# A change to a kernel

A Trainium2 kernel in raw Bass. Each change is traced through the code before it is run; then its result is given, and at the end why.

## The inputs

From the reference program:

~~~python
kernel_name = 'mk_hybrid_d1_jaxref_r8_07c625'
~~~

The reference program's inputs, by name, type and shape:

~~~text
L0_attn_a_x: float32 [16, 256, 128]
L0_attn_a_wq: float32 [128, 128]
L0_attn_a_wk: float32 [128, 128]
L0_attn_a_wv: float32 [128, 128]
L0_attn_b_w_q: float32 [16, 64, 128]
L0_attn_b_w_k: float32 [16, 64, 128]
L0_attn_b_w_v: float32 [16, 64, 128]
L0_attn_b_w_o: float32 [1024, 128]
L0_ffn_W1: float32 [8, 128, 512]
L0_ffn_b1: float32 [8, 512]
L0_ffn_W2: float32 [8, 512, 128]
L0_ffn_b2: float32 [8, 128]
L0_ffn_Wr: float32 [128, 8]
L0_ffn_br: float32 [8]
~~~

## The kernel

This version passes the check below. Parts that the changes do not touch are left out, as marked.

~~~python
from contextlib import ExitStack
import numpy as np
import concourse.bass as bass
from concourse import mybir
F32 = mybir.dt.float32
F32R = mybir.dt.float32r
BF16 = mybir.dt.bfloat16
I32 = mybir.dt.int32
ALU = mybir.AluOpType
ACT = mybir.ActivationFunctionType
AX = mybir.AxisListType
P = 128
NB, M, D = 16, 256, 128
TPB = M // P
NT = NB * TPB
H, DK = 16, 64
NPAIR = H // 2
E, F = 8, 512
FC = F // P
GROUPS = 2
GBS = (7, 9, 8, 8)
GB0 = tuple(k % GROUPS * GBS[k - k % GROUPS] for k in range(4))
GTS = tuple(n * TPB for n in GBS)
GT0 = tuple(n * TPB for n in GB0)
NJS = tuple(n + E - 1 for n in GTS)
NJ0 = tuple(k % GROUPS * NJS[k - k % GROUPS] for k in range(4))
GT, NJ = max(GTS), max(NJS)
NL = NJS[0] + NJS[1]
DI = D + 1
NONE = NT * P
W1W = F + FC
W2W = FC * D + D
RING = 4
EPS = 1e-5
SCALE_A = float(1.0 / np.sqrt(np.float32(D)))
SCALE_B = float(1.0 / np.sqrt(np.float32(DK)))
MASKED, HIGHEST = -3.0e38, 3.4e38
LENT = NL - 4 - NJS[0]
XCHUNKS = ((0, 4), (4, None))
C_ID, C_UP, C_ONE = 0, P, 2 * P
C_ZERO, C_MASK = 3 * P, 4 * P
C_E8 = 5 * P
C_SCAN = C_E8 + E
C_TILE = C_SCAN + E * sum(GTS)
C_W = C_TILE + NJ * E
def one_pass(ap):
    return ap.bitcast(F32R)
def ds(i, n=1):
    return bass.ds(i, n)
def fixed(v):
    return isinstance(v, int)
def wait(eng, sem, value):
    if not fixed(value) or value > 0:
        eng.wait_ge(sem, value)
def peeled(body, first, last, n=2):
    for s in range(first, last):
        body(s, s % n)
QUADS = NPAIR // 2
S_BANKS, T_BANK, QK_BANK, OUT_BANK, V_BANK = (0, 1, 2, 3), 4, 5, 6, 7
ONCE_BANK = S_BANKS[1]
def x_bank(s):
    return T_BANK if fixed(s) and s == 0 else ONCE_BANK
def expert_steps(step, first=0, beside=None):
    for s in range(first, NL + 5):
        step(s, s % RING)
        if beside is not None and NL - 1 <= s < NL + 3:
            beside(s - (NL - 1))
def batches(k):
    return NB * (k // GROUPS) + GB0[k] + GBS[k]
def has(b, n=NB):
    return not fixed(b) or 0 <= b < n
def build(nc, ids, x, wqk_a, wv_a, rope, w_q, w_k, wv_b, w_o, W1, b1t, W2, b2, Wr, br, cst, out):
    ctx = ExitStack()
    with ctx:
        def sb(name, shape, dt=F32):
            return ctx.enter_context(nc.sbuf_tensor(name, shape, dt))
        def sem(name):
            return ctx.enter_context(nc.semaphore(name))
        xs_dram = [nc.dram_tensor(f"xs_dram{k}", [P * NJS[k], DI], F32, kind="Internal").ap() for k in range(4)]
        yt_dram = [nc.dram_tensor(f"yt_dram{k}", [NONE + P * NJ, D], F32, kind="Internal").ap() for k in range(4)]
        X = sb("X", [P, NT, D])
        idle = sb("idle", [P, 512], BF16)
        CST = sb("CST", [P, C_W])
# ... lines 84 to 88 left out
        WQK = sb("WQK", [P, 4, D])
        WVA = sb("WVA", [P, D])
        ROPE = sb("ROPE", [P, 2, 2 * M])
        WQKh, WQKl = (sb(n, [P, 2, H * DK]) for n in ("WQKh", "WQKl"))
        WVBh, WVBl = (sb(n, [P, H * DK]) for n in ("WVBh", "WVBl"))
        WO = sb("WO", [P, NPAIR, D])
        W1S = sb("W1S", [P, E, W1W])
        W2S = sb("W2S", [P, E, W2W])
        WRS = sb("WRS", [P, E])
        BRS = sb("BRS", [P, E])
        LN = {}
# ... lines 100 to 107 left out
        TOK = sb("TOK", [P, NT, DI])
        XY = sb("XY", [P, NL, DI])
# ... lines 110 to 127 left out
        WQKB = yT[:, 0].rearrange("p a m -> p (a m)").rearrange("p (a c) -> p a c", a=2)
        WVB = pb.rearrange("p a b -> p (a b)")[:, 0:H * DK]
        yflat = yT.rearrange("p a b m -> p (a b m)")
        w2b2 = yflat[:, 0:RING * W2W].rearrange("p (r w) -> p r w", r=RING)
        hT = yflat[:, RING * W2W:RING * W2W + 2 * F].rearrange("p (a c t) -> p a c t", a=2, c=FC)
        fT = sb("fT", [P, 2, M])
        LG = sb("LG", [P, NT, E])
        GATE = sb("GATE", [P, NT])
        IDS = sb("IDS", [P, NT + NJ], I32)
        POS = sb("POS", [P, NT], I32)
        TE = sb("TE", [P, NL], I32)
        r_mx = sb("r_mx", [P, GT])
        r_sh = sb("r_sh", [P, GT, E])
        r_ex = sb("r_ex", [P, GT, E])
# ... lines 142 to 160 left out
        PS = ctx.enter_context(nc.psum_tensor("PS", [P, 8, 512], F32))
# ... lines 162 to 164 left out
        s_castb, s_half, s_zero, s_idle = sem("consts_cast"), sem("half_set"), sem("zeros_set"), sem("idle_set")
# ... lines 166 to 168 left out
             "out_ps", "x"))
        r_xT_ps, r_xT, r_lg_ps, r_lg = (sem("r_" + n) for n in ("xT_ps", "xT", "lg_ps", "lg"))
        s_nbF = sem("lnF_shift")
        r_step, r_exp, r_pre_ps = (sem("r_" + n) for n in ("step", "exp", "pre_ps"))
        scattered = [sem(f"scattered{k}") for k in range(4)]
        gathered = [sem(f"gathered{k}") for k in range(4)]
        last_gathered = [sem(f"last_gathered{q}") for q in range(4)]
        s_ids = sem("numbers_in")
        xs_in = [[sem(f"xs_in{k}_{c}") for c in range(len(XCHUNKS))] for k in range(4)]
        returned, lent_returned = [sem(f"returned{k}") for k in range(4)], sem("lent_returned")
        f_in, f_xT_ps, f_xT, f_w, f_h_ps, f_gelu, f_y_ps, f_y = (
            sem("f_" + n) for n in ("in", "xT_ps", "xT", "w", "h_ps", "gelu", "y_ps", "y"))
        b_wh, b_wl = (sem(n) for n in ("b_wh", "b_wl"))
        b_comb, b_xT_ps, b_xT, b_xl, b_v_ps, b_v, b_out_ps, b_x = (
            sem("b_" + n) for n in ("comb", "xT_ps", "xT", "xl", "v_ps", "v", "out_ps", "x"))
        b_qk_ps, b_qk, b_s_ps, b_nb, b_exp, b_rinv, b_p, b_pT_ps, b_pT, b_av, b_y = (
            sem("b_h" + n) for n in ("qk_ps", "qk", "s_ps", "nb", "exp", "rinv", "p", "pT_ps", "pT", "av", "y"))
        dve_waited, pool_waited = sem("dve_waited"), sem("pool_waited")
        x_done, s_out = sem("x_done"), sem("out_stored")
        block = ctx.enter_context(nc.Block())
        @block.sync
        def _(sp):
            xv = x.rearrange("b (t p) d -> p (b t) d", p=P)
            ov = out.rearrange("b (t p) d -> p (b t) d", p=P)
            def store(q0, q1):
                for q in range(q0, q1):
                    sp.wait_ge(x_done, q + 1)
                    sp.dma_start(ov[:, 4 * q:4 * q + 4, :], X[:, 4 * q:4 * q + 4, :]).then_inc(s_out, 16)
            sp.dma_start(X[:, 0:4, :], xv[:, 0:4, :]).then_inc(s_x0, 16)
            sp.dma_start(CST[:, :], cst).then_inc(s_cst, 16)
            sp.dma_start(IDS[:, :], ids).then_inc(s_ids, 16)
            sp.dma_start(WQK[:, :, :], wqk_a).then_inc(s_wa, 16)
            sp.dma_start(ROPE[:, :, :], rope).then_inc(s_wa, 16)
            sp.dma_start(X[:, 4:8, :], xv[:, 4:8, :]).then_inc(s_x1, 16)
            sp.dma_start(WVA[:, :], wv_a).then_inc(s_wa, 16)
            sp.dma_start(WRS[:, :], Wr).then_inc(s_wr, 16)
            sp.dma_start(BRS[:, :], br.rearrange("(a e) -> a e", a=1).to_broadcast([P, E])).then_inc(s_wr, 16)
            sp.dma_start(X[:, 8:NT, :], xv[:, 8:NT, :]).then_inc(s_x2, 16)
            sp.wait_ge(s_zero, 3)
            for k in range(4):
                sp.dma_start(xs_dram[k].rearrange("(p j) d -> p j d", p=P), XY[:, 0:NJS[k], :]).then_inc(s_xs0, 16)
            sp.dma_start(W1S[:, :, 0:F], W1.rearrange("e d f -> d e f")).then_inc(s_w1, 16)
            sp.dma_start(W1S[:, :, F:W1W], b1t).then_inc(s_w1, 16)
            for c in range(FC):
                sp.dma_start(W2S[:, :, c * D:(c + 1) * D],
                             W2[:, c * P:(c + 1) * P, :].rearrange("e p d -> p e d")).then_inc(s_w2, 16)
            sp.dma_start(W2S[:, :, FC * D:W2W], b2.rearrange("(a e) d -> a e d", a=1).to_broadcast([P, E, D])
                         ).then_inc(s_w2, 16)
            sp.dma_start(WQKB[:, 0, :], w_q).then_inc(s_wb, 16)
            sp.dma_start(WQKB[:, 1, :], w_k).then_inc(s_wb, 16)
            sp.dma_start(WVB, wv_b).then_inc(s_wb, 16)
            sp.dma_start(WO[:, :, :], w_o.rearrange("(a p) d -> p a d", p=P)).then_inc(s_wb, 16)
            for k in range(4):
                xsv = xs_dram[k].rearrange("(p j) d -> p j d", p=P)
                sp.wait_ge(scattered[k], 16 * GTS[k])
                for c, (j0, j1) in enumerate(XCHUNKS):
                    j1 = NJS[k] if j1 is None else j1
                    sp.dma_start(XY[:, NJ0[k] + j0:NJ0[k] + j1, :], xsv[:, j0:j1, :]).then_inc(xs_in[k][c], 16)
                if k % 2 == 1:
                    for kk in (k - 1, k):
                        if kk == 3:
                            store(0, GTS[2] // 4)
                        sp.wait_ge(returned[kk], 16 * (NJS[kk] - (LENT if kk == 1 else 0)))
                        if kk == 1:
                            sp.wait_ge(lent_returned, 16 * LENT)
                        t0, gt = GT0[kk], GTS[kk]
                        ytv = yt_dram[kk][t0 * P:(t0 + gt) * P, :].rearrange("(t p) d -> p t d", p=P)
                        for q in range(2) if kk == 3 else (0,):
                            a, b = (4 * q, 4 * q + 4) if kk == 3 else (0, gt)
                            sp.dma_start(TOK[:, t0 + a:t0 + b, 0:D], ytv[:, a:b, :]).then_inc(
                                last_gathered[q] if kk == 3 else gathered[kk], 16)
            store(GTS[2] // 4, GTS[2] // 4 + 2)
            sp.wait_ge(s_out, 8 * 16)
        @block.gpsimd
        def _(pool):
            nc.gpsimd.memset(XY[:, 0:NJ, 0:D], 0.0).then_inc(s_zero, 1)
            pool.wait_ge(s_ids, 16)
            nc.gpsimd.tensor_copy(XY[:, 0:NJ, D].bitcast(I32), IDS[:, NT:NT + NJ]).then_inc(s_zero, 1)
            nc.gpsimd.tensor_copy(TOK[:, :, D].bitcast(I32), IDS[:, 0:NT]).then_inc(s_zero, 1)
            pool.wait_ge(s_half, 1)
            def rstd(ln, n, slot):
                pool.wait_ge(ln["s_var"], n + 1)
                nc.gpsimd.tensor_tensor(ln["rstd"][:, slot, :], ln["var"][:, slot, :], half[:, :],
                                        ALU.pow).then_inc(ln["s_rstd"], 1)
            def scatter(k, t):
                tile = GT0[k] + t
                nc.gpsimd.indirect_dma_start(
                    out=xs_dram[k], out_offset=bass.IndirectOffsetOnAxis(ap=POS[:, tile:tile + 1], axis=0),
                    in_=TOK[:, tile, :], in_offset=None).then_inc(scattered[k], 16)
            def before_scatters(k):
                pool.wait_ge(r_step, STEPS * (k + 1))
                pool.wait_ge(LN["F"]["s_out"], batches(k))
                pool.wait_ge(s_xs0, 64)
            def give_back(k):
                for j in range(NJS[k]):
                    if k == 1 and j == LENT:
                        attn_b(0, 0)
                    tile = NJ0[k] + j
                    pool.wait_ge(f_y, NL * (k // GROUPS) + tile + 1)
                    nc.gpsimd.indirect_dma_start(
                        out=yt_dram[k],
                        out_offset=bass.IndirectOffsetOnAxis(ap=XY[:, tile, D:DI].bitcast(I32), axis=0),
                        in_=XY[:, tile, 0:D], in_offset=None).then_inc(
                            lent_returned if k == 1 and j < LENT else returned[k], 16)
            def attn_a(s, u):
                if has(s - 4):
                    rstd(LN["F"], s - 4, u)
                if has(s):
                    rstd(LN["A"], s, u)
                b = s - 1
                if has(b):
                    pool.wait_ge(a_qks, b + 1)
                    wait(pool, a_rope, b)
                    if fixed(b) and b == 0:
                        pool.wait_ge(s_wa, 48)
                    nc.gpsimd.tensor_tensor(rot[:, 1, :], qks[:, :], ROPE[:, 1, :], ALU.mult).then_inc(a_sin, 1)
            peeled(attn_a, 0, ROUTE0_AT - 1)
            attn_a(ROUTE0_AT - 1, (ROUTE0_AT - 1) % 2)
# ... lines 287 to 294 left out
            for t in range(GTS[1]):
                pool.wait_ge(f_in, SCATTER_PACE[0][t])
                scatter(1, t)
            def attn_b(s, u, more=None):
                hb, fb, gb, v = s - 1, s - 2, s - 3, (u + 1) % 2
                for q in range(QUADS):
                    b, t = (hb, q - 1) if q >= 1 else (fb, QUADS - 1)
                    for i in range(4):
                        if has(b):
                            pool.wait_ge(b_rinv, b * H + (4 * t + i + 1))
                            pool.sem_inc(pool_waited)
                            nc.gpsimd.tensor_scalar(pb[:, i, 0:P], pb[:, i, 0:P], rib[:, i, 0:1], 1.0,
                                                    ALU.mult, ALU.mult)
                            nc.gpsimd.tensor_scalar(pb[:, i, P:3 * P], pb[:, i, P:3 * P],
                                                    rib[:, i, 1:2], 1.0, ALU.mult, ALU.mult).then_inc(b_p, 1)
                        if more is not None:
                            more(4 * q + i)
                    if q == 1 and has(s):
                        rstd(LN["B"], s, u)
                    if q == 3 and has(fb):
                        rstd(LN["F"], fb + NB, u)
            def scatter2(h):
                if h == 0:
                    before_scatters(2)
                for t in range(GTS[2] * h // H, GTS[2] * (h + 1) // H):
                    scatter(2, t)
# ... lines 321 to 326 left out
            for t in range(GTS[3]):
                pool.wait_ge(f_in, NL + SCATTER_PACE[1][t])
                scatter(3, t)
            give_back(2)
            give_back(3)
        @block.scalar
        def _(act):
            def router_copy(n, slot, bank):
                act.wait_ge(r_xT_ps, n + 1)
                wait(act, r_lg_ps, n - 1)
                nc.scalar.copy(fT[:, slot, :], PS[:, bank, 0:M]).then_inc(r_xT, 1)
            def attn_a(s, u, beside=None):
                v = (u + 1) % 2
                b = s - 1
                if has(b):
                    act.wait_ge(a_xT_ps, b + 1)
                    wait(act, a_v_ps, b - 1)
                    nc.scalar.copy(xnT[:, v, :], PS[:, 4, 0:M]).then_inc(a_xT, 1)
                b = s - 5
                if has(b):
                    router_copy(b, v, 7)
                b = s - 3
                if has(b):
                    act.wait_ge(a_pT_ps, b + 1)
                    wait(act, a_out_ps, b - 1)
                    nc.scalar.copy(pTa[:, v, :, :], PS[:, 3, :].rearrange("p (t m) -> p t m", t=TPB)).then_inc(a_pT, 1)
                b = s - 1
                if has(b):
                    act.wait_ge(a_qk_ps, b + 1)
                    wait(act, a_sin, b)
                    nc.scalar.copy(qks[:, :], PS[:, 1, :]).then_inc(a_qks, 1)
                if beside is not None:
                    beside()
                b = s - 4
                if has(b):
                    act.wait_ge(s_nbF, b + 1)
                    for i in range(TPB):
                        last = nc.scalar.activation(TOK[:, TPB * b + i, 0:D], X[:, ds(TPB * b + i), :], ACT.Identity,
                                                    bias=nbF[:, u, i:i + 1], scale=LN["F"]["rstd"][:, u, i:i + 1])
                    last.then_inc(LN["F"]["s_out"], 1)
                b = s - 2
                if has(b):
                    act.wait_ge(a_nb, b + 1)
                    wait(act, a_pT_ps, b - 1)
                    wait(act, a_rinv, b - 1)
                    for i in range(TPB):
                        last = nc.scalar.activation(pa[:, u, i, :], PS[:, 2, i * M:(i + 1) * M], ACT.Exp,
                                                    bias=nba[:, u, i:i + 1], scale=SCALE_A,
                                                    accum_out=rsa[:, u, i:i + 1])
                    last.then_inc(a_exp, 1)
                b = s - 1
                if has(b):
                    act.wait_ge(a_v_ps, b + 1)
                    wait(act, a_out_ps, b - 1)
                    nc.scalar.copy(va[:, v, :, :], PS[:, 5, 0:TPB * D].rearrange("p (t d) -> p t d", t=TPB)).then_inc(a_v, 1)
            def route(k):
                act.wait_ge(r_step, STEPS * k + SHIFT_STEP)
                nc.scalar.activation(r_ex[:, 0:GTS[k], :], r_sh[:, 0:GTS[k], :], ACT.Exp).then_inc(r_exp, 1)
            def load_table(function):
                nc.scalar.activation(unread[:, :], half[:, :], function)
            def experts(layer):
                n0 = NL * layer
                def ring(j):
                    return n0 if fixed(j) and j < 2 else n0 + (j - 1)
                def step(s, u):
                    w, v = u % 2, (u + 1) % 2
                    j = s - 2
                    if has(j, NL):
                        act.wait_ge(f_xT_ps, n0 + (j + 1))
                        wait(act, f_h_ps, ring(j))
                        nc.scalar.copy(xsT[:, w, :], PS[:, 2 + w, 0:P]).then_inc(f_xT, 1)
                    j = s - 3
                    if has(j, NL):
                        act.wait_ge(f_h_ps, n0 + (j + 1))
                        wait(act, f_y_ps, ring(j))
                        for c in range(FC):
                            last = nc.scalar.activation(hT[:, v, c, :], PS[:, v, c * P:(c + 1) * P], ACT.Gelu,
                                                        bias=w1b1[:, v, F + c:F + c + 1])
                        last.then_inc(f_gelu, 1)
                route(GROUPS * layer + 1)
                load_table(ACT.Gelu)
                expert_steps(step, 0, first_quarter if layer == 0 else None)
            def first_quarter(i):
                attn_b(0, 0, i, i + 1)
            def weight_parts(q):
                if q == 0:
                    act.wait_ge(s_wb, 64)
                c = slice(q % 2 * 512, q % 2 * 512 + 512)
                nc.scalar.copy(one_pass(WQKh[:, q // 2, c]), WQKB[:, q // 2, c]).then_inc(b_wh, 1)
            def attn_b(s, u, q0=0, q1=QUADS):
                hb, fb, gb, v = s - 1, s - 2, s - 3, (u + 1) % 2
                def exp(b, hh):
                    cnt = b * H + hh
                    act.wait_ge(b_nb, cnt + 1)
                    wait(act, b_pT_ps, cnt - 3)
                    wait(act, b_rinv, cnt - 3)
                    r, bank = hh % 4, S_BANKS[hh % 4]
                    nc.scalar.activation(pb[:, r, 0:P], PS[:, bank, 0:P], ACT.Exp, bias=nbb[:, r, 0:1],
                                         scale=-1.0, accum_out=rsb[:, r, 0:1])
                    nc.scalar.activation(pb[:, r, P:3 * P], PS[:, bank, P:3 * P], ACT.Exp,
                                         bias=nbb[:, r, 1:2], scale=-1.0,
                                         accum_out=rsb[:, r, 1:2]).then_inc(b_exp, 1)
                def qk_copy(n, i):
                    act.wait_ge(b_qk_ps, n + 1)
                    wait(act, b_s_ps, n - 1)
                    nc.scalar.copy(qk[:, i, :, :].rearrange("p a m -> p (a m)"), PS[:, QK_BANK, :]).then_inc(b_qk, 1)
                def y_copy(b, pair, bank):
                    act.wait_ge(b_av, b * NPAIR + (pair + 1))
                    if pair == 0:
                        wait(act, b_out_ps, b - 1)
                    nc.scalar.copy(yT[:, v if b is hb else u, pair, :], PS[:, bank, 0:M]).then_inc(b_y, 1)
                for q in range(q0, q1):
                    n = hb * NPAIR + 2 * q
                    b, t = (hb, q - 1) if q >= 1 else (fb, QUADS - 1)
                    if has(b):
                        exp(b, 4 * t)
                        exp(b, 4 * t + 1)
                    if has(hb):
                        qk_copy(n, 0)
                    if has(b):
                        exp(b, 4 * t + 2)
                    if has(hb):
                        qk_copy(n + 1, 1)
                    if q == 1 and has(gb):
                        router_copy(gb + NB, v, ONCE_BANK)
                    if q == 3 and has(s):
                        act.wait_ge(b_xT_ps, s + 1)
                        nc.scalar.copy(one_pass(xh[:, u, :]), PS[:, x_bank(s), 0:M]).then_inc(b_xT, 1)
                    if has(hb):
                        act.wait_ge(b_v_ps, hb * QUADS + (q + 1))
                        nc.scalar.copy(vb[:, v, :, q * M:(q + 1) * M],
                                       PS[:, V_BANK, :].rearrange("p (t c) -> p t c", t=TPB)).then_inc(b_v, 1)
                    if has(b):
                        exp(b, 4 * t + 3)
                    bb, pair = (hb, 2 * q - 3) if q >= 2 else (fb, 2 * q + 5)
                    if has(bb):
                        y_copy(bb, pair, QK_BANK)
                    if has(b):
                        y_copy(b, 2 * t, T_BANK)
# ... lines 466 to 474 left out
            attn_b(ROUTE2_AT - 1, (ROUTE2_AT - 1) % 2)
            attn_b(ROUTE2_AT, ROUTE2_AT % 2, 0, 1)
            route(2)
            attn_b(ROUTE2_AT, ROUTE2_AT % 2, 1, QUADS)
            peeled(attn_b, ROUTE2_AT + 1, 19)
            experts(1)
            act.wait_ge(returned[3], 16 * NJS[3])
            ytv = yt_dram[3][GT0[3] * P:NONE, :].rearrange("(t p) d -> p t d", p=P)
            for q in range(2, GTS[3] // 4):
                nc.scalar.dma_start(TOK[:, GT0[3] + 4 * q:GT0[3] + 4 * q + 4, 0:D], ytv[:, 4 * q:4 * q + 4, :]).then_inc(
                    last_gathered[q], 16)
            ov = out.rearrange("b (t p) d -> p (b t) d", p=P)
            for q in range(GTS[2] // 4 + 2, 8):
                act.wait_ge(x_done, q + 1)
                nc.scalar.dma_start(ov[:, 4 * q:4 * q + 4, :], X[:, 4 * q:4 * q + 4, :]).then_inc(s_out, 16)
        @block.vector
        def _(dve):
            nc.vector.memset(idle[:, :], 0.0).then_inc(s_idle, 1)
            nc.vector.memset(half[:, :], -0.5).then_inc(s_half, 1)
            def bn_stats(ln, n, tile, slot):
                dve.sem_inc(dve_waited)
                for i in range(TPB):
                    last = nc.vector.bn_stats(ln["stats"][:, slot, i, :], X[:, ds(tile + i), :])
                last.then_inc(ln["s_stats"], 1)
            def bn_aggr(ln, n, slot):
                dve.wait_ge(ln["s_stats"], n + 1)
                dve.sem_inc(dve_waited)
                for i in range(TPB):
                    last = nc.vector.bn_aggr(ln["mv"][:, slot, i, :], ln["stats"][:, slot, i, :])
                last.then_inc(ln["s_mv"], 1)
            def norm_var(ln, n, slot):
                dve.wait_ge(ln["s_mv"], n + 1)
                nc.vector.tensor_scalar(ln["var"][:, slot, :], ln["mv"][:, slot, :, 1], EPS, None,
                                        ALU.add).then_inc(ln["s_var"], 1)
            def norm_stats(ln, n, tile, slot):
                bn_stats(ln, n, tile, slot)
                bn_aggr(ln, n, slot)
                norm_var(ln, n, slot)
            def norm_apply(ln, n, tile, slot):
                dve.wait_ge(ln["s_rstd"], n + 1)
                for i in range(TPB):
                    to = TOK[:, tile + i, 0:D] if ln is LN["F"] else ln["out"][:, slot, i, :]
                    last = nc.vector.tensor_scalar(to, X[:, ds(tile + i), :],
                                                   ln["mv"][:, slot, i, 0:1], ln["rstd"][:, slot, i:i + 1],
                                                   ALU.subtract, ALU.mult)
                last.then_inc(ln["s_out"], 1)
            def logits(n, tile, bank):
                dve.wait_ge(r_lg_ps, n + 1)
                nc.vector.tensor_tensor(LG[:, ds(tile, TPB), :],
                                        PS[:, bank, M:M + TPB * E].rearrange("p (t e) -> p t e", t=TPB),
                                        BRS[:, None, :].to_broadcast([P, TPB, E]), ALU.add).then_inc(r_lg, 1)
            def attn_a(s, u, parts=()):
                v = (u + 1) % 2
                def part():
                    for _ in parts:
                        return
# ... lines 531 to 546 left out
                if has(b):
                    dve.wait_ge(a_exp, b + 1)
                    nc.vector.reciprocal(ria[:, v, :], rsa[:, v, :]).then_inc(a_rinv, 1)
                f = s - 4
                if has(s):
# ... lines 552 to 562 left out
                if has(f):
                    wait(dve, LN["F"]["s_out"], f - 1)
                    norm_var(LN["F"], f, u)
                part()
# ... lines 567 to 572 left out
                if has(b):
# ... lines 574 to 576 left out
                    wait(dve, a_rope, b)
                    nc.vector.tensor_tensor(rot[:, 0, :], PS[:, 0, :], ROPE[:, 0, :], ALU.mult).then_inc(a_rot, 1)
                part()
                if has(f):
                    dve.wait_ge(LN["F"]["s_rstd"], f + 1)
                    nc.vector.scalar_tensor_tensor(out=nbF[:, u, :], in0=LN["F"]["mv"][:, u, :, 0], scalar=-1.0,
                                                   in1=LN["F"]["rstd"][:, u, :], op0=ALU.mult,
                                                   op1=ALU.mult).then_inc(s_nbF, 1)
                part()
                b = s - 2
# ... lines 587 to 598 left out
                if has(b):
                    dve.wait_ge(a_max, b + 1)
                    nc.vector.tensor_scalar(nba[:, u, :], mxa[:, u, :], -SCALE_A, None, ALU.mult).then_inc(a_nb, 1)
                part()
                if has(s) and not (fixed(s) and s == 1):
# ... lines 604 to 608 left out
                if has(b):
# ... lines 610 to 612 left out
                    nc.vector.tensor_tensor(qk[:, v, :, :].rearrange("p a m -> p (a m)"), rot[:, 0, :], rot[:, 1, :],
                                            ALU.add).then_inc(a_rope, 1)
                part()
            def route(k):
# ... lines 617 to 623 left out
                ps, cmp, te = r_ps[:, 0:2 * E * gt], r_cmp[:, 0:nj, :], r_te[:, 0:nj]
                def e_t(ap):
                    return ap.rearrange("p (e t) -> p e t", e=E)
                done = [STEPS * k]
                def then(ins):
                    done[0] += 1
                    ins.then_inc(r_step, 1)
                    yield
                    dve.wait_ge(r_step, done[0])
                def over_e(ap):
                    return ap.unsqueeze(2).to_broadcast([P, gt, E])
                dve.wait_ge(r_lg, batches(k))
# ... lines 636 to 641 left out
                yield from then(nc.vector.reduce_max(best, eq, AX.X))
                yield from then(nc.vector.tensor_tensor(e_t(hot).rearrange("p e t -> p t e"),
                                             e8[:, None, :].to_broadcast([P, gt, E]), over_e(best),
                                             ALU.is_equal))
                dve.wait_ge(r_exp, k + 1)
                yield from then(nc.vector.reduce_sum(den, ex, AX.X))
                yield from then(nc.vector.reciprocal(GATE[:, t0:t0 + gt], den))
                dve.wait_ge(r_pre_ps, k + 1)
                yield from then(nc.vector.tensor_copy(ps, PS[:, ROUTE_PLACES[k][0], ROUTE_PLACES[k][1]:ROUTE_PLACES[k][1] + 2 * E * gt]))
                assert done[0] == STEPS * k + READ_STEP
                pre = e_t(r_ps[:, 0:E * gt])
                tot = r_ps[:, E * gt:2 * E * gt]
                yield from then(nc.vector.tensor_tensor_scan(inc,
# ... lines 655 to 682 left out
            def experts(layer):
                n0 = NL * layer
                def ring(j):
                    return n0 if fixed(j) and j < 2 else n0 + (j - 1)
                parts = route(GROUPS * layer + 1)
                def part():
                    next(parts, None)
                def step(s, u):
                    v, w, r = (u + 1) % 2, u % 2, u % RING
                    part()
                    if has(s - 2, NL):
                        e = dve.value_load(TE[0:1, ds(s - 2)], min_val=0, max_val=E - 1)
                    j = s - 5
                    if has(j, NL):
                        n = n0 + j
                        dve.wait_ge(f_y_ps, n + 1)
                        nc.vector.tensor_tensor(XY[:, ds(j), 0:D], PS[:, 6 + v, 0:D],
                                                w2b2[:, (u - 5) % RING, FC * D:W2W], ALU.add).then_inc(f_y, 1)
                    part()
                    j = s - 2
                    if has(j, NL):
                        n = n0 + j
                        if fixed(j) and j == 0 and layer == 0:
                            dve.wait_ge(s_w1, 32)
                            dve.wait_ge(s_w2, 16 * (FC + 1))
                        wait(dve, f_h_ps, ring(j))
                        wait(dve, f_gelu, ring(j))
                        nc.vector.tensor_copy(w1b1[:, w, :], W1S[:, ds(e), :])
                    part()
                    if has(j, NL):
                        wait(dve, f_y, n0 if fixed(j) and j < RING else n0 + (j - (RING - 1)))
                        nc.vector.tensor_copy(w2b2[:, (u - 2) % RING, :], W2S[:, ds(e), :]).then_inc(f_w, 1)
                    if fixed(s) and layer == 1 and 0 <= s - (NL + 1) < min(4, GTS[2] // 4):
                        quarter(s - (NL + 1))
                    part()
                    j = s
                    if has(j, NL):
                        for kk in range(GROUPS):
                            for c, (j0, _) in enumerate(XCHUNKS):
                                if fixed(j) and j == (NJS[GROUPS * layer] if kk else j0):
                                    dve.wait_ge(xs_in[GROUPS * layer + kk][c], 16)
                        wait(dve, f_xT_ps, ring(j))
                        nc.vector.tensor_copy(xs1[:, w, :], XY[:, ds(j), 0:D]).then_inc(f_in, 1)
                for _ in range(AHEAD[layer]):
                    next(parts)
                woven = -((AHEAD[layer] - STEPS) // 4)
                for s in range(woven):
                    step(s, s % RING)
                for _ in parts:
                    pass
                expert_steps(step, woven, first_quarter if layer == 0 else None)
            def first_quarter(i):
                if i == QUADS - 1:
                    dve.wait_ge(b_wh, 5)
                    nc.vector.tensor_tensor(one_pass(WVBl[:, :]), WVB, WVBh[:, :], ALU.subtract).then_inc(b_wl, 1)
                attn_b(0, 0, i, i + 1)
            def weight_parts(q):
                c = slice(q % 2 * 512, q % 2 * 512 + 512)
                dve.wait_ge(b_wh, q + 1)
                nc.vector.tensor_tensor(one_pass(WQKl[:, q // 2, c]), WQKB[:, q // 2, c], WQKh[:, q // 2, c],
                                        ALU.subtract).then_inc(b_wl, 1)
            def combine(tile, s_inc):
                for i in range(TPB):
                    last = nc.vector.scalar_tensor_tensor(
                        out=X[:, ds(tile + i), :], in0=TOK[:, ds(tile + i), 0:D], scalar=GATE[:, ds(tile + i)],
                        in1=X[:, ds(tile + i), :], op0=ALU.mult, op1=ALU.add)
                if s_inc is not None:
                    last.then_inc(s_inc, 1)
            def quarter(q):
                dve.wait_ge(gathered[2] if 4 * q < GTS[2] else last_gathered[q - GTS[2] // 4], 16)
                for b in range(2):
                    combine(4 * q + TPB * b, x_done if b == 1 else None)
            def attn_b(s, u, q0=0, q1=QUADS, parts=(), so_many=(0, 0, 0, 0)):
                hb, fb, gb, v = s - 1, s - 2, s - 3, (u + 1) % 2
                def maximum(b, hh):
                    dve.wait_ge(b_s_ps, b * NPAIR + (hh // 2 + 1))
                    dve.sem_inc(dve_waited)
                    for c0, c1, m in ((0, P, C_MASK), (P, 3 * P, C_ZERO)):
                        ps = PS[:, S_BANKS[hh % 4], c0:c1]
                        last = nc.vector.tensor_tensor_reduce(
                            ps, ps, CST[:, m:m + c1 - c0], -SCALE_B, HIGHEST, ALU.add, ALU.min,
                            nbb[:, hh % 4, c0 // P:c0 // P + 1])
                    last.then_inc(b_nb, 1)
                def reciprocal(b, hh):
                    cnt = b * H + hh
                    dve.wait_ge(b_exp, cnt + 1)
                    wait(dve, b_p, cnt - 3)
                    nc.vector.reciprocal(rib[:, hh % 4, :], rsb[:, hh % 4, :]).then_inc(b_rinv, 1)
                def pT_copy(b, hh, bank):
                    dve.wait_ge(b_pT_ps, b * H + (hh + 1))
                    wait(dve, b_av, b * NPAIR + (hh // 2 - 1))
                    nc.vector.tensor_copy(pT[:, hh % 4, :], PS[:, bank, 0:3 * P]).then_inc(b_pT, 1)
                def part(left):
                    left[0] -= 1
                    if left[0] >= 0:
                        for _ in parts:
                            return
                for q in range(q0, q1):
# ... lines 781 to 805 left out
                    if q == 2 and has(fb):
# ... lines 807 to 809 left out
                        nc.vector.tensor_tensor(X[:, ds(TPB * fb, TPB), :],
                                                PS[:, OUT_BANK, 0:TPB * D].rearrange("p (t d) -> p t d", t=TPB),
                                                X[:, ds(TPB * fb, TPB), :], ALU.add).then_inc(b_x, 1)
                    if has(b):
                        reciprocal(b, 4 * t + 2)
# ... lines 815 to 827 left out
                    if q == 0 and has(s):
                        if s in GB0[0:GROUPS]:
                            dve.wait_ge(gathered[GB0.index(s)], 16)
                        combine(TPB * s, b_comb)
                    if q == 0 and has(gb):
# ... lines 833 to 868 left out
            parts = route(2)
            attn_b(ROUTE2_AT, ROUTE2_AT % 2, parts=parts, so_many=(6, 2, 4, 7))
            attn_b(ROUTE2_AT + 1, (ROUTE2_AT + 1) % 2, parts=parts, so_many=(7, 3, 0, 0))
            attn_b(ROUTE2_AT + 2, ROUTE2_AT % 2)
            peeled(attn_b, ROUTE2_AT + 3, 19)
            experts(1)
            for q in range(min(4, GTS[2] // 4), 8):
                quarter(q)
        @block.tensor
        def _(pe):
            mm, tr = nc.tensor.matmul, nc.tensor.transpose
            def split(ps, lhs, rhs):
                mm(ps, one_pass(lhs[0]), one_pass(rhs[0]), start=True, stop=False)
                mm(ps, one_pass(lhs[0]), one_pass(rhs[1]), start=False, stop=False)
                return mm(ps, one_pass(lhs[1]), one_pass(rhs[0]), start=False, stop=True)
            def keep_clock(n, bank):
                for _ in range(n):
                    mm(PS[:, bank, :], idle[:, 0:P], idle[:, :], start=True, stop=True)
            def router_T(n, bank):
                pe.wait_ge(LN["F"]["s_out"], n + 1)
                for i in range(TPB):
                    last = tr(PS[:, bank, i * P:(i + 1) * P], TOK[:, TPB * (n % NB) + i, 0:D], ident)
                last.then_inc(r_xT_ps, 1)
            def router(n, slot, bank):
                pe.wait_ge(r_xT, n + 1)
                for i in range(TPB):
                    last = mm(PS[:, bank, M + i * E:M + (i + 1) * E], fT[:, slot, i * P:(i + 1) * P], WRS[:, :],
                              start=True, stop=True)
                last.then_inc(r_lg_ps, 1)
            def attn_a(s, u, beside=None):
                v = (u + 1) % 2
                b = s - 1
                if has(b):
                    pe.wait_ge(LN["A"]["s_out"], b + 1)
                    wait(pe, a_xT, b)
                    for i in range(TPB):
# ... lines 905 to 963 left out
            def route(k):
                bank, c0 = ROUTE_PLACES[k]
                pe.wait_ge(s_castb, 1)
                pe.wait_ge(r_step, STEPS * k + HOT_STEP)
                n = E * GTS[k]
                hot = r_hot[:, 0:n]
                mm(PS[:, bank, c0:c0 + n], upperb[:, :], hot, start=True, stop=True)
                mm(PS[:, bank, c0 + n:c0 + 2 * n], onesb[:, :], hot, start=True,
                   stop=True).then_inc(r_pre_ps, 1)
            def experts(layer):
                n0 = NL * layer
                def ring(j):
                    return n0 if fixed(j) and j < 2 else n0 + (j - 1)
                def step(s, u):
                    v, w, r = (u + 1) % 2, u % 2, u % RING
                    j = s - 1
                    if has(j, NL):
                        n = n0 + j
                        pe.wait_ge(f_in, n + 1)
                        wait(pe, f_xT, ring(j))
                        tr(PS[:, 2 + v, 0:P], xs1[:, v, :], ident).then_inc(f_xT_ps, 1)
                    j = s - 3
                    if has(j, NL):
                        n = n0 + j
                        pe.wait_ge(f_xT, n + 1)
                        pe.wait_ge(f_w, n + 1)
                        wait(pe, f_gelu, ring(j))
                        for c in range(FC):
                            last = mm(PS[:, v, c * P:(c + 1) * P], w1b1[:, v, c * P:(c + 1) * P], xsT[:, v, :],
                                      start=True, stop=True)
                        last.then_inc(f_h_ps, 1)
                    j = s - 4
                    if has(j, NL):
                        n = n0 + j
                        pe.wait_ge(f_gelu, n + 1)
                        wait(pe, f_y, ring(j))
                        for c in range(FC):
                            last = mm(PS[:, 6 + w, 0:D], hT[:, w, c, :], w2b2[:, r, c * D:(c + 1) * D],
                                      start=c == 0, stop=c == FC - 1)
                        last.then_inc(f_y_ps, 1)
                route(GROUPS * layer + 1)
                keep_clock((6, 0)[layer], 4)
                step(0, 0)
                step(1, 1)
                step(2, 2)
                keep_clock((6, 10)[layer], 4)
                expert_steps(step, 3, first_quarter if layer == 0 else None)
            def first_quarter(i):
                attn_b(0, 0, i, i + 1)
            def attn_b(s, u, q0=0, q1=QUADS):
                hb, fb, gb, v = s - 1, s - 2, s - 3, (u + 1) % 2
                def qk_project(p, x_):
                    for w in range(2):
                        last = split(PS[:, QK_BANK, w * M:(w + 1) * M],
                                     [w_[:, w, p * P:(p + 1) * P] for w_ in (WQKh, WQKl)], x_)
                    last.then_inc(b_qk_ps, 1)
                def transposes(b, hh, bank):
                    pe.wait_ge(b_p, b * H + (hh + 1))
                    for c in range(3):
                        last = tr(PS[:, bank, c * P:(c + 1) * P], pb[:, hh % 4, c * P:(c + 1) * P], ident)
                    last.then_inc(b_pT_ps, 1)
                def product(b, pair, bank):
                    for c, (k0, a0, a1) in enumerate(((0, 0, M), (P, M, 3 * P))):
                        for i in range(2):
                            hh = 2 * pair + i
                            last = mm(PS[i * DK:(i + 1) * DK, bank, k0:M],
                                      vb[:, v if b is hb else u, c, hh * DK:(hh + 1) * DK],
                                      pT[:, hh % 4, a0:a1], start=c == 0, stop=c == 1, skip_group_check=True)
                    last.then_inc(b_av, 1)
                def scores(n, half):
                    pe.wait_ge(b_qk, n + half + 1)
                    wait(pe, b_exp, 2 * (n + half) - 2)
                    for q0, k1, c0 in ((0, P, 0), (P, M, P)):
                        for i in range(2):
                            r = slice(i * DK, (i + 1) * DK)
                            last = mm(PS[:, S_BANKS[2 * half + i], c0:c0 + k1], qk[r, half, 0, q0:q0 + P],
                                      qk[r, half, 1, 0:k1], start=True, stop=True)
                    last.then_inc(b_s_ps, 1)
# ... lines 1042 to 1136 left out
STEPS, SHIFT_STEP, HOT_STEP, READ_STEP = 28, 2, 6, 9
ROUTE2_AT = GBS[2] + 3
ROUTE0_AT = GBS[0] + 5
SCATTERS_A = (0, 0, 2, 2, 2, 3, 3, 2, 0)
ROUTE_PLACES = ((4, M), (5, 0), (6, M), (5, 0))
AHEAD = (8, 0)
SCATTER_PACE = (tuple(2 + 3 * t // 4 for t in range(GTS[1])), tuple(7 + 3 * t // 4 for t in range(GTS[3])))
_OUT = (NB, M, D)
# ... lines 1145 to 1160 left out
    for k, gt in enumerate(GTS):
# ... lines 1162 to 1165 left out
def kernel(**inputs):
# ... lines 1167 to 1194 left out
    args = [nc.dram_tensor(n, v.shape, mybir.dt.from_np(v.dtype), kind="ExternalInput").ap()
            for n, v in arrays.items()]
    out = nc.dram_tensor("out_dram", _OUT, F32, kind="ExternalOutput").ap()
# ... lines 1198 to 1201 left out
~~~

## The check

Each version is built for the chip and then run in the instruction-level simulator with its race detector on. The run must end, and the outputs must be finite and agree with the reference within bounds. A version can fail by a data race, a semaphore race, a deadlock, NaN or inf, wrong values, a read of memory that it has not written, or a refusal by the build. The simulator fills memory that was never written with NaN and refuses most reads of bytes that still belong to an earlier tile.

## Change 1, to the kernel above

~~~diff
--- before.py
+++ after.py
@@ -26,7 +26,7 @@
 NJ0 = tuple(k % GROUPS * NJS[k - k % GROUPS] for k in range(4))
 GT, NJ = max(GTS), max(NJS)
 NL = NJS[0] + NJS[1]
-DI = D + 1
+DI = D + 2
 NONE = NT * P
 W1W = F + FC
 W2W = FC * D + D
@@ -132,7 +132,6 @@
         hT = yflat[:, RING * W2W:RING * W2W + 2 * F].rearrange("p (a c t) -> p a c t", a=2, c=FC)
         fT = sb("fT", [P, 2, M])
         LG = sb("LG", [P, NT, E])
-        GATE = sb("GATE", [P, NT])
         IDS = sb("IDS", [P, NT + NJ], I32)
         POS = sb("POS", [P, NT], I32)
         TE = sb("TE", [P, NL], I32)
@@ -172,7 +171,7 @@
         r_step, r_exp, r_pre_ps = (sem("r_" + n) for n in ("step", "exp", "pre_ps"))
         scattered = [sem(f"scattered{k}") for k in range(4)]
         gathered = [sem(f"gathered{k}") for k in range(4)]
-        last_gathered = [sem(f"last_gathered{q}") for q in range(4)]
+        s_base, f_plain = sem("base_stored"), sem("f_plain")
         s_ids = sem("numbers_in")
         xs_in = [[sem(f"xs_in{k}_{c}") for c in range(len(XCHUNKS))] for k in range(4)]
         returned, lent_returned = [sem(f"returned{k}") for k in range(4)], sem("lent_returned")
@@ -204,7 +203,7 @@
             sp.dma_start(WRS[:, :], Wr).then_inc(s_wr, 16)
             sp.dma_start(BRS[:, :], br.rearrange("(a e) -> a e", a=1).to_broadcast([P, E])).then_inc(s_wr, 16)
             sp.dma_start(X[:, 8:NT, :], xv[:, 8:NT, :]).then_inc(s_x2, 16)
-            sp.wait_ge(s_zero, 3)
+            sp.wait_ge(s_zero, 4)
             for k in range(4):
                 sp.dma_start(xs_dram[k].rearrange("(p j) d -> p j d", p=P), XY[:, 0:NJS[k], :]).then_inc(s_xs0, 16)
             sp.dma_start(W1S[:, :, 0:F], W1.rearrange("e d f -> d e f")).then_inc(s_w1, 16)
@@ -224,24 +223,25 @@
                 for c, (j0, j1) in enumerate(XCHUNKS):
                     j1 = NJS[k] if j1 is None else j1
                     sp.dma_start(XY[:, NJ0[k] + j0:NJ0[k] + j1, :], xsv[:, j0:j1, :]).then_inc(xs_in[k][c], 16)
+                if k == 3:
+                    sp.dma_start(ov[:, GT0[3]:NT, :], X[:, GT0[3]:NT, :]).then_inc(s_base, 16)
                 if k % 2 == 1:
                     for kk in (k - 1, k):
                         if kk == 3:
-                            store(0, GTS[2] // 4)
+                            break
                         sp.wait_ge(returned[kk], 16 * (NJS[kk] - (LENT if kk == 1 else 0)))
                         if kk == 1:
                             sp.wait_ge(lent_returned, 16 * LENT)
                         t0, gt = GT0[kk], GTS[kk]
                         ytv = yt_dram[kk][t0 * P:(t0 + gt) * P, :].rearrange("(t p) d -> p t d", p=P)
-                        for q in range(2) if kk == 3 else (0,):
-                            a, b = (4 * q, 4 * q + 4) if kk == 3 else (0, gt)
-                            sp.dma_start(TOK[:, t0 + a:t0 + b, 0:D], ytv[:, a:b, :]).then_inc(
-                                last_gathered[q] if kk == 3 else gathered[kk], 16)
-            store(GTS[2] // 4, GTS[2] // 4 + 2)
-            sp.wait_ge(s_out, 8 * 16)
+                        sp.dma_start(TOK[:, t0:t0 + gt, 0:D], ytv).then_inc(gathered[kk], 16)
+            store(0, GTS[2] // 4)
+            sp.wait_ge(returned[3], 16 * NJS[3])
+            sp.wait_ge(s_out, GTS[2] // 4 * 16)
         @block.gpsimd
         def _(pool):
             nc.gpsimd.memset(XY[:, 0:NJ, 0:D], 0.0).then_inc(s_zero, 1)
+            nc.gpsimd.memset(XY[:, 0:NJ, D + 1], 0.0).then_inc(s_zero, 1)
             pool.wait_ge(s_ids, 16)
             nc.gpsimd.tensor_copy(XY[:, 0:NJ, D].bitcast(I32), IDS[:, NT:NT + NJ]).then_inc(s_zero, 1)
             nc.gpsimd.tensor_copy(TOK[:, :, D].bitcast(I32), IDS[:, 0:NT]).then_inc(s_zero, 1)
@@ -265,9 +265,18 @@
                         attn_b(0, 0)
                     tile = NJ0[k] + j
                     pool.wait_ge(f_y, NL * (k // GROUPS) + tile + 1)
+                    if k == 3:
+                        if j == 0:
+                            pool.wait_ge(s_base, 16)
+                        nc.gpsimd.indirect_dma_start(
+                            out=out.rearrange("b t d -> (b t) d"),
+                            out_offset=bass.IndirectOffsetOnAxis(ap=XY[:, tile, D:D + 1].bitcast(I32), axis=0),
+                            in_=XY[:, tile, 0:D], in_offset=None, bounds_check=NONE - 1, oob_is_err=False,
+                            compute_op=ALU.add).then_inc(returned[3], 16)
+                        continue
                     nc.gpsimd.indirect_dma_start(
                         out=yt_dram[k],
-                        out_offset=bass.IndirectOffsetOnAxis(ap=XY[:, tile, D:DI].bitcast(I32), axis=0),
+                        out_offset=bass.IndirectOffsetOnAxis(ap=XY[:, tile, D:D + 1].bitcast(I32), axis=0),
                         in_=XY[:, tile, 0:D], in_offset=None).then_inc(
                             lent_returned if k == 1 and j < LENT else returned[k], 16)
             def attn_a(s, u):
@@ -478,15 +487,6 @@
             attn_b(ROUTE2_AT, ROUTE2_AT % 2, 1, QUADS)
             peeled(attn_b, ROUTE2_AT + 1, 19)
             experts(1)
-            act.wait_ge(returned[3], 16 * NJS[3])
-            ytv = yt_dram[3][GT0[3] * P:NONE, :].rearrange("(t p) d -> p t d", p=P)
-            for q in range(2, GTS[3] // 4):
-                nc.scalar.dma_start(TOK[:, GT0[3] + 4 * q:GT0[3] + 4 * q + 4, 0:D], ytv[:, 4 * q:4 * q + 4, :]).then_inc(
-                    last_gathered[q], 16)
-            ov = out.rearrange("b (t p) d -> p (b t) d", p=P)
-            for q in range(GTS[2] // 4 + 2, 8):
-                act.wait_ge(x_done, q + 1)
-                nc.scalar.dma_start(ov[:, 4 * q:4 * q + 4, :], X[:, 4 * q:4 * q + 4, :]).then_inc(s_out, 16)
         @block.vector
         def _(dve):
             nc.vector.memset(idle[:, :], 0.0).then_inc(s_idle, 1)
@@ -645,7 +645,7 @@
                                              ALU.is_equal))
                 dve.wait_ge(r_exp, k + 1)
                 yield from then(nc.vector.reduce_sum(den, ex, AX.X))
-                yield from then(nc.vector.reciprocal(GATE[:, t0:t0 + gt], den))
+                yield from then(nc.vector.reciprocal(TOK[:, t0:t0 + gt, D + 1], den))
                 dve.wait_ge(r_pre_ps, k + 1)
                 yield from then(nc.vector.tensor_copy(ps, PS[:, ROUTE_PLACES[k][0], ROUTE_PLACES[k][1]:ROUTE_PLACES[k][1] + 2 * E * gt]))
                 assert done[0] == STEPS * k + READ_STEP
@@ -696,8 +696,10 @@
                     if has(j, NL):
                         n = n0 + j
                         dve.wait_ge(f_y_ps, n + 1)
+                        last_group = layer == 1 and j >= NJS[2]
                         nc.vector.tensor_tensor(XY[:, ds(j), 0:D], PS[:, 6 + v, 0:D],
-                                                w2b2[:, (u - 5) % RING, FC * D:W2W], ALU.add).then_inc(f_y, 1)
+                                                w2b2[:, (u - 5) % RING, FC * D:W2W], ALU.add).then_inc(
+                                                    f_plain if last_group else f_y, 1)
                     part()
                     j = s - 2
                     if has(j, NL):
@@ -708,6 +710,12 @@
                         wait(dve, f_h_ps, ring(j))
                         wait(dve, f_gelu, ring(j))
                         nc.vector.tensor_copy(w1b1[:, w, :], W1S[:, ds(e), :])
+                    j = s - 5
+                    if layer == 1 and NJS[2] <= j < NL:
+                        dve.wait_ge(f_plain, j - NJS[2] + 1)
+                        nc.vector.tensor_scalar(XY[:, j, 0:D], XY[:, j, 0:D], XY[:, j, D + 1:D + 2], None,
+                                                ALU.mult).then_inc(f_y, 1)
+                    j = s - 2
                     part()
                     if has(j, NL):
                         wait(dve, f_y, n0 if fixed(j) and j < RING else n0 + (j - (RING - 1)))
@@ -744,12 +752,12 @@
             def combine(tile, s_inc):
                 for i in range(TPB):
                     last = nc.vector.scalar_tensor_tensor(
-                        out=X[:, ds(tile + i), :], in0=TOK[:, ds(tile + i), 0:D], scalar=GATE[:, ds(tile + i)],
+                        out=X[:, ds(tile + i), :], in0=TOK[:, ds(tile + i), 0:D], scalar=TOK[:, tile + i, D + 1:D + 2],
                         in1=X[:, ds(tile + i), :], op0=ALU.mult, op1=ALU.add)
                 if s_inc is not None:
                     last.then_inc(s_inc, 1)
             def quarter(q):
-                dve.wait_ge(gathered[2] if 4 * q < GTS[2] else last_gathered[q - GTS[2] // 4], 16)
+                dve.wait_ge(gathered[2], 16)
                 for b in range(2):
                     combine(4 * q + TPB * b, x_done if b == 1 else None)
             def attn_b(s, u, q0=0, q1=QUADS, parts=(), so_many=(0, 0, 0, 0)):
@@ -872,7 +880,7 @@
             attn_b(ROUTE2_AT + 2, ROUTE2_AT % 2)
             peeled(attn_b, ROUTE2_AT + 3, 19)
             experts(1)
-            for q in range(min(4, GTS[2] // 4), 8):
+            for q in range(min(4, GTS[2] // 4), GTS[2] // 4):
                 quarter(q)
         @block.tensor
         def _(pe):
~~~

### Trace

1. The hunks in order.
   - `DI = D + 2`: rows of TOK, XY and xs_dram grow from 129 to 130 words.
   - GATE is removed.
   - `last_gathered` is replaced by `s_base` and `f_plain`.
   - SP waits `s_zero` at 4, and Pool gains a memset of XY column D+1.
   - SP copies X tiles 16..31 to `out` with `s_base`, drops the gather of group 3, and ends on `returned[3]` and four stores.
   - `give_back(3)` becomes an accumulating scatter into `out` with a bounds check; the other index slice becomes `D:D + 1`.
   - ACT loses its tail.
   - `route` writes the gate into TOK column D+1.
   - `experts` increments `f_plain` for the last group, then scales XY by its column D+1 and increments `f_y`.
   - `combine` reads the gate from TOK; `quarter` runs only for q 0..3.

2. Constants. GTS = (14, 18, 16, 16), GT0 = (0, 14, 0, 16), NJS = (21, 25, 23, 23), NJ0 = (0, 21, 0, 23), NL = 46, NJ = 25, NONE = 4096. Layer 1 puts group 2 in XY tiles 0..22 and group 3 in 23..45.

3. Space. TOK grows by 32*4 = 128 bytes, XY by 46*4 = 184, and GATE gives back 128, so the growth is 184 bytes per partition. Some allocations are in omitted lines, so the total cannot be formed.

4. Are all 130 words of each row written before they are read? The xs_dram initial copies read `XY[:, 0:NJS[k], :]`, at most 25 tiles. Columns 0..D-1, D+1 and D of tiles 0..24 are written by three Pool instructions, and a fourth writes TOK column D. There are four increments, and SP waits for 4. The scatters read `TOK[:, tile, :]`; column D+1 is written by `reciprocal(TOK[:, t0:t0 + gt, D + 1], den)` inside route k, and `pool.wait_ge(r_step, STEPS * (k + 1))` follows the whole route. Each token row therefore carries its gate, and padding rows carry 0.0.

5. Can the shared gate column be overwritten too early? Route 2 writes tiles 0..15 starting at attn_b step 11. The readers of the old values are the combines of steps 0..7, whose `b_comb` increments DVE itself waits for in the same steps, and the scatters of groups 0 and 1. SP waits for those scatters before the loads that lead to `gathered[0]` and `gathered[1]`, and DVE waits on these at s = 0 and s = 7. Route 3 writes tiles 16..31 in `experts(1)`, after `peeled(attn_b, ROUTE2_AT + 3, 19)` has combined all sixteen batches. Gathers write only `0:D`, as do the printed LN writes, so column D+1 survives until `quarter` reads it.

6. The combine operand: `TOK[:, tile + i, D + 1:D + 2]` is [128, 1] fp32 in SBUF, a legal pointer scalar. Its value is produced under an `r_step` wait inside `route`, so the same-engine staleness that the Trainium skill's VectorE page warns of does not arise.

7. The split of `f_y`. In layer 1 at s = 28, j = 23: the add increments `f_plain` to 1. The scale then waits `j - NJS[2] + 1` = 1, multiplies in place and increments `f_y` to 46 + 24 = 70. Pool for tile 23 waits 46*1 + 23 + 1 = 70. At s = 40, j = 35, the wait is 13 and `f_y` becomes 82. At s = 50, j = 45, the wait is 23 and `f_y` becomes 92, Pool's last value. Tile 22 still uses the plain increment, giving 69, so the sequence has no gap. `j = s - 2` is restored before the w2b2 block.

8. Could the later increment close a cycle? PE at step s waits `f_y` for n0 + (s - 5), thus tiles up to s - 6, which DVE scales at its step s - 1. DVE at step s - 1 needs `f_y_ps` of tile s - 6, from PE step s - 2. That runs backwards in steps. DVE's own w2b2 wait at step s asks for n0 + (s - 5), also finished at step s - 1. No cycle. The bank guard still holds: `f_y` is now later than the PSUM read, and the scale waits for that read through `f_plain`.

9. Does the scale read a loaded gate? At j = 23 DVE waits for both chunks of `xs_in[3]`, since kk = 1 compares with NJS[2] = 23. Those loads cover all DI columns. The in-place output names exactly the input's addresses, and the scalar column D+1 is outside it.

10. The base copy. Is X final for tiles 16..31? SP has passed `scattered[3]`, which follows `pool.wait_ge(LN["F"]["s_out"], batches(3))`, 32. Those norms read X after the attention add on DVE. The only later X writers are quarters, now q 0..3, tiles 0..15. The source is stable, and `s_base` is issued before SP waits on `returned[2]`, so Pool's wait on it in `give_back(3)` cannot hang.

11. The accumulate. The Trainium skill's DMA page gives accumulation to DMAs issued from GpSimd, which this is, and warns that a destination repeated in one DMA, or bytes touched by another access in flight, lose additions. Each token has one row in the sorted list (`POS` gives each token one place), so real indices are unique over all 23 DMAs. The base write has landed: `pool.wait_ge(s_base, 16)`. The concurrent stores from `store(0, 4)` cover tiles 0..15, rows 0..2047; group 3's real rows are 2048..4095. No byte is shared.

12. Padding. Earlier these rows went to yt_dram at rows from NONE on, as its size `NONE + P * NJ` shows, and gather reads stopped at NONE. With `bounds_check=NONE - 1` and `oob_is_err=False` they are dropped. The table filling IDS is in omitted lines. Could a padding index be below NONE? The old gather would then have read padding results over tokens, which the row layout exists to avoid. Even so, a padding gate of 0.0 makes the addend zero.

13. Row numbering. `yt_dram` was read as `(t p)`, row = tile*128 + p. `out` as `(b t) d` has row b*256 + m, the same number because the tile is 2b + m//128. The result is X + gate*y, as `combine` gave before.

14. Ends of waits. `store(0, 4)` needs `x_done` up to 4, from quarters 0..3 at s = 47..50. They need `gathered[2]`, which needs tiles 0..22 only. `s_out` reaches 4*16. `returned[3]` reaches 16*23 and SP waits for it, so the last adds are in before the end. The inner `break` leaves only the kk loop, after kk = 2. ACT's removed tail incremented `s_out` and `last_gathered`, neither of which is still expected beyond these counts.

15. Could the race detector take an indirect write as covering all of `out`, against the stores to rows 0..2047? Unordered scatters into one xs_dram tensor already run together under the same check, which suggests actual rows are compared. The accesses themselves are disjoint, so no fault follows from the printed lines.

16. Weighing. No printed line yields a fault. The riskiest new access is the accumulating scatter into `out`, closed by `pool.wait_ge(s_base, 16)` and by the disjoint rows. What remains open is the 184 bytes and the detector's view of the indirect writes. The forecast is a pass.

Verdict before the run: it passes the check (chance of passing: 78 in 100).

### Result

The version passed the check.

## Why change 1 passed

A near version produced NaN or inf:

~~~text
NonfiniteError: yt_dram3 has 65536 nan elements, 100%
~~~

From that version to this one (the hunks that bear on the fault; 10 others are left out):

~~~diff
--- before.py
+++ after.py
@@ -173,5 +172,5 @@
         scattered = [sem(f"scattered{k}") for k in range(4)]
         gathered = [sem(f"gathered{k}") for k in range(4)]
-        last_gathered = [sem(f"last_gathered{q}") for q in range(4)]
+        s_base, f_plain = sem("base_stored"), sem("f_plain")
         s_ids = sem("numbers_in")
         xs_in = [[sem(f"xs_in{k}_{c}") for c in range(len(XCHUNKS))] for k in range(4)]
@@ -225,8 +224,10 @@
                     j1 = NJS[k] if j1 is None else j1
                     sp.dma_start(XY[:, NJ0[k] + j0:NJ0[k] + j1, :], xsv[:, j0:j1, :]).then_inc(xs_in[k][c], 16)
+                if k == 3:
+                    sp.dma_start(ov[:, GT0[3]:NT, :], X[:, GT0[3]:NT, :]).then_inc(s_base, 16)
                 if k % 2 == 1:
                     for kk in (k - 1, k):
                         if kk == 3:
-                            store(0, GTS[2] // 4)
+                            break
                         sp.wait_ge(returned[kk], 16 * (NJS[kk] - (LENT if kk == 1 else 0)))
                         if kk == 1:
@@ -266,8 +266,17 @@
                     tile = NJ0[k] + j
                     pool.wait_ge(f_y, NL * (k // GROUPS) + tile + 1)
+                    if k == 3:
+                        if j == 0:
+                            pool.wait_ge(s_base, 16)
+                        nc.gpsimd.indirect_dma_start(
+                            out=out.rearrange("b t d -> (b t) d"),
+                            out_offset=bass.IndirectOffsetOnAxis(ap=XY[:, tile, D:D + 1].bitcast(I32), axis=0),
+                            in_=XY[:, tile, 0:D], in_offset=None, bounds_check=NONE - 1, oob_is_err=False,
+                            compute_op=ALU.add).then_inc(returned[3], 16)
+                        continue
                     nc.gpsimd.indirect_dma_start(
                         out=yt_dram[k],
-                        out_offset=bass.IndirectOffsetOnAxis(ap=XY[:, tile, D:DI].bitcast(I32), axis=0),
-                        in_=XY[:, tile, 0:D], in_offset=None, **({"compute_op": ALU.add} if k == 3 else {})).then_inc(
+                        out_offset=bass.IndirectOffsetOnAxis(ap=XY[:, tile, D:D + 1].bitcast(I32), axis=0),
+                        in_=XY[:, tile, 0:D], in_offset=None).then_inc(
                             lent_returned if k == 1 and j < LENT else returned[k], 16)
             def attn_a(s, u):
~~~

The easiest place to break is the accumulating scatter of group 3: with `compute_op=ALU.add` the DMA reads its destination before it writes, so each destination row must already hold a value.

Here the destination is `out`. SP first copies `X[:, GT0[3]:NT, :]` into tiles 16..31, rows 2048..4095, and Pool issues `pool.wait_ge(s_base, 16)` before the first of the 23 scatters. The DMA page supplies the rule on the chip: an accumulate reads its destination and writes it later, and a full completion count means the data has landed. X is already final there: `before_scatters(3)`, whose call is among the left-out lines, waits for all 32 norm outputs, and the quarters now write only tiles 0..15.

Padding rows have no place in `out`. By the intent of `bounds_check=NONE - 1, oob_is_err=False` they are dropped; the table behind their indices is left out.

The near version added into `yt_dram[k]` for k == 3. No printed line writes that tensor before the scatter, and the simulator fills unwritten memory with NaN, so NaN plus the expert result is NaN: "yt_dram3 has 65536 nan elements, 100%". Of the lines that differ, the new destination, the base copy and the wait on `s_base` remove this fault. On a chip the near version would likely add stale DRAM bytes (not run).

The trace in hindsight. The forecast was right. Step 11 decided it, with step 10: the base write lands before the first add, and the rows do not overlap the stores to 0..2047. It argued from lost additions; it did not state that an unwritten destination would give NaN, which is the near version's fault.



Steps 11 and 12 rest on left-out lines for unique indices and for padding rows from NONE on. Step 12's fallback, "a padding gate of 0.0 makes the addend zero", would not suffice: by the DMA page a row repeated in one DMA keeps exactly one addend, which could be the zero. Steps 3 and 15 left space and the detector's view of indirect writes open; the pass settles both for the build and the simulator only.

To carry over. When a scatter is turned into an accumulating DMA, check that every destination row it can reach is written, and that write's completion waited for, before the first add, and that rows with no destination are kept out.
